# A change to a kernel

A Trainium2 kernel in raw Bass. Each change is traced through the code before it is run; then its result is given, and at the end why.

## The inputs

From the reference program:

~~~python
kernel_name = 'mk_cond_resid_d4_seqx_r4_4f458f'
~~~

The reference program's inputs, by name, type and shape:

~~~text
x: float32 [2, 1024, 256]
condB_zX: float32 [2]
condB_zY: float32 [2]
condB_zR: float32 [2]
itok_B_0_2: int32 [2]
itok_B_0_15: int32 [2]
fside_Bx8_0: float32 [2, 8]
condB_sharedgateprob: float32 [2]
L1_cond_W1: float32 [256, 64]
L1_cond_b1: float32 [64]
L1_cond_v: float32 [64]
L2_cond_fc1_w: float32 [1024, 256]
L2_cond_fc1_b: float32 [1024]
L2_cond_fc2_w: float32 [192, 1024]
L2_cond_fc2_b: float32 [192]
L2_cond_experts_w: float32 [16, 64, 1024]
L2_cond_experts_b: float32 [16, 64]
L3_cond_Wg: float32 [8, 256, 1024]
L3_cond_Wu: float32 [8, 256, 1024]
L3_cond_Wd: float32 [8, 1024, 256]
L3_cond_Sg: float32 [256, 1024]
L3_cond_Su: float32 [256, 1024]
L3_cond_Sd: float32 [1024, 256]
~~~

## The kernel

This version passes the check below. Parts that the changes do not touch are left out, as marked.

~~~python
import concourse.bass as bass
from concourse import mybir
from contextlib import ExitStack
def stencil_attention_experts(nc, x_rows, scalars, types, expert_ids, w1, b1, v, fc1_w, fc1_b, fc2_w, fc2_b,
                              experts_w, experts_b, moe_w, out):
    f32 = mybir.dt.float32
    f32r = mybir.dt.float32r
    i32 = mybir.dt.int32
    ALU = mybir.AluOpType
    ACT = mybir.ActivationFunctionType
    AX = mybir.AxisListType.X
    P = 128
    B, S = x_rows.shape[1:]
    D = x_rows.shape[0] - 2
    DC = D // P
    T = B * S
    TB = 512
    NT = T // TB
    NTB = S // TB
    A = w1.shape[1]
    F = fc1_b.shape[0] * fc1_b.shape[1]
    FC = F // P
    KC = S // P
    E = moe_w.shape[0]
    EG = E - 1
    WE = moe_w.shape[2]
    WQ = WE // NT
    PIECES = FC // 2
    WP = WQ // PIECES
    UP = DC * F
    SHARED = fc2_w.shape[2]
    NEG = -1e30
# ... lines 33 to 39 stand in the diff
        def sem(name):
            return ctx.enter_context(nc.semaphore(name))
        xT = sb("xT", [P, DC, T])
        x_hi = sb("x_hi", [P, DC, T], f32r)
        raw = sb("raw", [P, WE])
        w_hi = [sb("w_hi0", [P, WE], f32r)]
        w_lo = [sb("w_lo0", [P, WE], f32r)]
        ident = sb("ident", [P, P])
        ones = sb("ones", [P, P])
        NB = P + KC * KC + KC
        blend_src = sb("blend_src", [P, 3, NB])
        blend = sb("blend", [P, B, NB])
        same_chunk = sb("same_chunk", [P, KC, KC])
        sc_in = sb("sc_in", [P, scalars.shape[0]])
        type_i = sb("type_i", [P, B], i32)
        type_f = sb("type_f", [P, B])
        sel = sb("sel", [P, 3, B])
        ids = sb("ids", [1, B], i32)
        c0 = sb("c0", [P, B])
        neg_zr = sb("neg_zr", [P, B])
        one_less_sg = sb("one_less_sg", [P, B])
        gate = sb("gate", [P, E, NT])
        w1_sb = sb("w1_sb", [P, DC, A])
        b1_sb = sb("b1_sb", [A, 1])
        v_sb = sb("v_sb", [A, 1])
        v_wide = sb("v_wide", [A, P])
        table_probe = sb("table_probe", [A, 1])
        fc1_bias = sb("fc1_bias", [P, FC])
        out_bias = sb("out_bias", [P, B, DC])
        inner_max = sb("inner_max", [P, B, KC])
# ... lines 70 to 76 stand in the diff
        outer_sum = sb("outer_sum", [P, B, KC])
        recip = sb("recip", [P, B, KC])
        outer_w = sb("outer_w", [P, B, KC])
        outer_diag = sb("outer_diag", [P, B, KC, KC])
        ctx_sb = sb("ctx_sb", [KC, B, D])
        with ExitStack() as early:
            def eb(name, shape, dt=f32):
                return early.enter_context(nc.sbuf_tensor(name, shape, dt))
            nb_all = eb("nb_all", [P, DC, T])
            x_up = eb("x_up", [P, B, DC, S])
            x_dn = eb("x_dn", [P, B, DC, S])
            poly = eb("poly", [P, B, DC, S])
        x_nb = nb_all[:, :, T - S:T]
        x_tok = x_up[:, :, :, :].rearrange("p b c (h s) -> p b (c h) s", s=D)
        attn = x_dn[0:A, :, 0, :]
        probs = x_dn[:, :, 1, :].rearrange("p b (k l) -> p b k l", l=P)
        probs_t = poly[:, :, 0, :].rearrange("p b (k l) -> p b k l", l=P)
        outer_t = poly[0:KC, :, 1, :]
        x_lo = sb("x_lo", [P, DC, T], f32r)
        w_hi.append(sb("w_hi1", [P, WE], f32r))
        w_lo.append(sb("w_lo1", [P, WE], f32r))
        stage = sb("stage", [P, PAIR, TB])
        hidden = sb("hidden", [P, PAIR, TB])
        h_hi = sb("h_hi", [P, RING, TB], f32r)
        h_lo = sb("h_lo", [P, RING, TB], f32r)
        ps = ctx.enter_context(nc.psum_tensor("ps", [P, 8, TB], f32))
# ... lines 103 to 108 stand in the diff
        ids_in = sem("ids_in")
        w1_in = sem("w1_in")
        bias_in = sem("bias_in")
        x_in = [sem(f"x_in{b}") for b in range(B)]
        rows_in = [[sem(f"rows_in{b}_{h}") for h in range(NTB)] for b in range(B)]
        fc1_in = sem("fc1_in")
        fc_in = sem("fc_in")
        raw_in = [sem(f"raw_in{q}") for q in range(NT)]
        dve_step = sem("dve_step")
        coef_done = sem("coef_done")
        pool_step = sem("pool_step")
# ... lines 120 to 125 stand in the diff
        scores_ps = sem("scores_ps")
# ... lines 127 to 136 stand in the diff
        ctx_ps = sem("ctx_ps")
        ctx_done = sem("ctx_done")
        probs_scaled = sem("probs_scaled")
        outer_scaled = sem("outer_scaled")
        probst_ps = sem("probst_ps")
        probst_done = sem("probst_done")
        outert_ps = sem("outert_ps")
        outert_done = sem("outert_done")
        pooled_ps = sem("pooled_ps")
        x2_done = sem("x2_done")
        fc_hi_split = sem("fc_hi_split")
        fc_split = sem("fc_split")
        fc_up = sem("fc_up")
        gelu_done = sem("gelu_done")
        fc_h_ready = sem("fc_h_ready")
        down_done = sem("down_done")
        out_free = sem("out_free")
        x2_summed = sem("x2_summed")
        x2_hi_done = sem("x2_hi_done")
        fc_summed = sem("fc_summed")
        x3_hi_done = sem("x3_hi_done")
# ... lines 158 to 168 left out
        CUTS = [(0, TB + 8), (TB + 8, S)]
# ... lines 170 to 172 left out
        FCW = UP + FC * P * (1 + B)
        FCP = FC * P
        def fc2_cols(tile, b, c):
            at = FC2[b] if c == 0 else FC2B[b]
            return tile[:, at:at + FC * P].rearrange("p (k m) -> p k m", m=P)
        @block.sync
        def _(sp):
# ... lines 180 to 191 left out
            sp.dma_start(w1_sb[:, :, :], w1.rearrange("(c p) a -> p c a", p=P)).then_inc(w1_in, 16)
            sp.dma_start(b1_sb[:, :], b1.unsqueeze(1)).then_inc(w1_in, 16)
            sp.dma_start(v_sb[:, :], v.unsqueeze(1)).then_inc(w1_in, 16)
# ... lines 195 to 207 left out
            sp.wait_ge(fc_split, FCW // FCP)
# ... lines 209 to 216 left out
            for t in range(NT):
                sp.wait_ge(out_free, 1 + (E - 1) * NT + t + 1)
                sp.dma_start(out.rearrange("(c p) t -> p c t", p=P)[:, :, t * TB:(t + 1) * TB],
                             xT[:, :, t * TB:(t + 1) * TB]).then_inc(stored, 16)
            sp.wait_ge(stored, 16 * NT)
        @block.gpsimd
        def _(pool):
            nc.gpsimd.memset(ident[:, :], 0.0).then_inc(pool_step, 1)
            nc.gpsimd.memset(ones[:, :], 1.0).then_inc(pool_step, 1)
            nc.gpsimd.memset(same_chunk[:, :, :], 0.0).then_inc(pool_step, 1)
            nc.gpsimd.memset(blend_src[:, :, :], 0.0).then_inc(pool_step, 1)
            pool.wait_ge(pool_step, 4)
            masks = [blend_src[:, i, 0:P] for i in range(3)]
            flags = [blend_src[:, i, P:P + KC * KC].rearrange("p (k c) -> p k c", c=KC) for i in range(3)]
            counts = [blend_src[:, i, P + KC * KC:NB] for i in range(3)]
            def fill_where(tile, compare, fill, pattern, row):
                return nc.gpsimd.affine_select(out=tile, in_=tile, compare_op=compare, fill=fill, base=0,
                                               pattern=pattern, channel_multiplier=row)
            fill_where(ident[:, :], ALU.not_equal, 1.0, [[-1, P]], 1)
            fill_where(masks[0], ALU.is_ge, NEG, [[-1, P]], 1)
            fill_where(masks[1], ALU.is_ge, NEG, [[1, P]], -1)
            fill_where(masks[2], ALU.not_equal, NEG, [[-1, P]], 1)
            fill_where(flags[0], ALU.is_gt, NEG, [[1, KC], [-1, KC]], 0)
            fill_where(flags[1], ALU.is_gt, NEG, [[-1, KC], [1, KC]], 0)
            fill_where(flags[2], ALU.not_equal, NEG, [[1, KC], [-1, KC]], 0)
            fill_where(same_chunk[:, :, :], ALU.not_equal, 1.0, [[1, KC], [-1, KC]], 0)
            nc.gpsimd.iota(counts[0], [[P, KC]], base=1, channel_multiplier=1, allow_small_or_imprecise_dtypes=True)
            nc.gpsimd.iota(counts[1], [[-P, KC]], base=S, channel_multiplier=-1, allow_small_or_imprecise_dtypes=True)
            nc.gpsimd.memset(counts[2], float(S - 1)).then_inc(consts_done, 1)
            def rows_sum(b, h):
                s0, s1 = CUTS[h]
# ... lines 248 to 255 stand in the diff
                nc.gpsimd.tensor_tensor(w_lo[0][:, at:at + FCP], raw[:, at:at + FCP],
                                        w_hi[0][:, at:at + FCP].bitcast(f32), ALU.subtract).then_inc(fc_split, 1)
            rows_sum(1, 0)
            rows_sum(1, 1)
        @block.scalar
        def _(act):
            act.dma_start(sc_in[:, :], scalars.partition_broadcast(P)).then_inc(scal_in, 16)
            act.dma_start(type_i[:, :], types.partition_broadcast(P)).then_inc(types_in, 16)
            act.dma_start(ids[:, :], expert_ids.unsqueeze(0)).then_inc(ids_in, 16)
            def stencil_poly(b, h):
                s0, s1 = CUTS[h]
                act.wait_ge(x_in[b], 16)
                nc.scalar.activation(poly[:, b, :, s0:s1], xT[:, :, b * S + s0:b * S + s1], ACT.Identity,
                                     bias=c0[:, b:b + 1], scale=neg_zr[:, b:b + 1]).then_inc(poly_done, 1)
            def score_layer(b, h):
                act.wait_ge(attn_ps, b * NTB + h + 1)
                nc.scalar.activation(attn[:, b, h * TB:(h + 1) * TB], ps[0:A, 4 * b + h, :], ACT.Tanh,
# ... lines 273 to 297 stand in the diff
                    nc.scalar.activation(w_hi[0][:, i * FCP:(i + 1) * FCP], raw[:, i * FCP:(i + 1) * FCP],
                                         ACT.Copy).then_inc(fc_hi_split, 1)
            def x_high(tb, summed, done):
                for c in range(DC):
                    act.wait_ge(summed, DC * tb + c + 1)
                    nc.scalar.activation(x_hi[:, c, tb * TB:(tb + 1) * TB], xT[:, c, tb * TB:(tb + 1) * TB],
                                         ACT.Copy).then_inc(done, 1)
            act.wait_ge(coef_done, 1)
            stencil_poly(0, 0)
            stencil_poly(0, 1)
            act.dma_start(fc1_bias[:, :], fc1_b).then_inc(bias_in, 16)
            for b in range(B):
                act.dma_start(out_bias[:, b, 0:1], fc2_b[0:P].unsqueeze(1)).then_inc(bias_in, 16)
# ... lines 311 to 340 stand in the diff
            def weight_piece(slot, tb, i, n):
                at = tb * WQ + i * WP
                nc.scalar.activation(w_hi[slot][:, ds(at, WP)], raw[:, ds(at, WP)], ACT.Copy).then_inc(whi_done, 1)
            act.wait_ge(bias_in, 16 * (1 + 3 * B))
            for tb in range(NT):
                for k in range(FC):
                    n = FC * tb + k
                    act.wait_ge(fc_up, n + 1)
                    act.wait_ge(fc_h_ready, n + 1)
                    nc.scalar.activation(stage[:, n % PAIR, :], ps[:, n % PAIR, :], ACT.Gelu,
                                         bias=fc1_bias[:, k:k + 1]).then_inc(gelu_done, 1)
                    act.wait_ge(down_done, n + 1)
                    act.wait_ge(gelu_done, PAIR + n + 1)
                    nc.scalar.activation(h_hi[:, k % RING, :], stage[:, n % PAIR, :], ACT.Copy).then_inc(fc_hi_done, 1)
                    for stage_of_1 in between.get((tb, k), []):
                        stage_of_1()
                    if tb >= NTB:
                        at = (tb - NTB) * FC + k
                        if at == 0:
                            act.wait_ge(pooled_ps, NT)
                        act.wait_ge(raw_in[at // PIECES], 16)
                        weight_piece(1, at // PIECES, at % PIECES, 0)
            def expert_block(e, slot, tb, split):
                for k in range(FC):
# ... lines 365 to 367 left out
                    nc.scalar.activation(stage[:, k % PAIR, :], ps[:, PAIR_BANK[k % PAIR], :], ACT.Silu) \
# ... lines 369 to 371 left out
            x_high(NT - 1, fc_summed, x3_hi_done)
# ... lines 373 to 385 left out
        def _(dve):
            steps = [0]
            def link(ins):
                steps[0] += 1
                ins.then_inc(dve_step, 1)
                dve.wait_ge(dve_step, steps[0])
            def wide(ap, axis, shape):
                return ap.unsqueeze(axis).to_broadcast(shape)
            nc.vector.sem_inc(gelu_done, PAIR)
            nc.vector.sem_inc(fc_h_ready, PAIR)
            nc.vector.sem_inc(mul_done, PAIR)
            nc.vector.sem_inc(down_done, RING)
            nc.vector.sem_inc(out_free, 1)
            dve.wait_ge(scal_in, 16)
            link(nc.vector.tensor_tensor(c0[:, :], sc_in[:, ZX:ZX + B], sc_in[:, ZY:ZY + B], ALU.add))
            link(nc.vector.tensor_scalar(c0[:, :], c0[:, :], -2.0, 1.0, ALU.mult, ALU.add))
            link(nc.vector.tensor_tensor(c0[:, :], c0[:, :], sc_in[:, ZR:ZR + B], ALU.add))
            nc.vector.tensor_scalar(neg_zr[:, :], sc_in[:, ZR:ZR + B], -1.0, None, ALU.mult).then_inc(coef_done, 1)
            def gates():
                link(nc.vector.tensor_scalar(one_less_sg[:, :], sc_in[:, SG:SG + B], -1.0, 1.0, ALU.mult, ALU.add))
                for t in range(NT):
                    b = t // NTB
# ... lines 408 to 426 stand in the diff
                dve.wait_ge(poly_done, NTB * b + h + 1)
                link(nc.vector.tensor_tensor(part, part, xT[:, :, b * S + s0:b * S + s1], ALU.mult))
            def stencil_tokens(b, h):
                s0, s1 = CUTS[h]
                xb = xT[:, :, b * S:(b + 1) * S]
                dve.wait_ge(x_in[b], 16)
                if h == 0:
                    nc.vector.tensor_scalar(x_nb[:, :, 0:1], xb[:, :, 1:2], 2.0, None, ALU.mult) \
                      .then_inc(dve_step, 1)
                else:
                    nc.vector.tensor_scalar(x_nb[:, :, S - 1:S], xb[:, :, S - 2:S - 1], 2.0, None, ALU.mult) \
                      .then_inc(dve_step, 1)
                steps[0] += 1
                s0, s1 = max(s0, 1), min(s1, S - 1)
                link(nc.vector.tensor_tensor(x_nb[:, :, s0:s1], xb[:, :, s0 - 1:s1 - 1], xb[:, :, s0 + 1:s1 + 1],
                                             ALU.add))
            def stencil_rows(b, h):
                s0, s1 = CUTS[h]
                part = poly[:, b, :, s0:s1]
                dve.wait_ge(rows_summed, NTB * b + h + 1)
                link(nc.vector.scalar_tensor_tensor(part, x_up[:, b, :, s0:s1], sc_in[:, ZX + b:ZX + b + 1], part,
                                                    ALU.mult, ALU.add))
            def stencil_last(b, h):
                s0, s1 = h * TB, (h + 1) * TB
# ... lines 451 to 502 stand in the diff
                                               x_hi[:, c, at:at + TB].bitcast(f32), ALU.subtract)
            def pooled_added(tb):
                b, h = tb // NTB, tb % NTB
                dve.wait_ge(pooled_ps, tb + 1)
                for c in range(DC):
                    xs = xT[:, c, tb * TB:(tb + 1) * TB]
                    nc.vector.tensor_tensor(xs, xs, ps[:, 4 * b + 2 * c + h, :], ALU.add).then_inc(x2_summed, 1)
            def x2_low(tb):
                for c in range(DC):
                    dve.wait_ge(x2_hi_done, DC * tb + c + 1)
                    last = x_low(tb, c)
                last.then_inc(x2_done, 1)
            def x3_low(tb):
                for c in range(DC):
                    dve.wait_ge(x3_hi_done, DC * tb + c + 1)
                    last = x_low(tb, c)
                last.then_inc(x3_done, 1)
            stencil_tokens(0, 0)
            stencil_tokens(0, 1)
            stencil_square(0, 0)
            stencil_rows(0, 0)
            stencil_last(0, 0)
# ... lines 525 to 538 stand in the diff
            stencil_square(1, 0)
            stencil_square(1, 1)
            pooled_added(0)
            x2_low(0)
            pooled_added(1)
            x2_low(1)
            between = {(0, 0): [lambda: stencil_tokens(1, 0)],
                       (0, 1): [lambda: stencil_tokens(1, 1), lambda: stencil_rows(1, 0)],
# ... lines 547 to 558 stand in the diff
                       (2, 4): [lambda: x3_low(1)],
                       (3, 2): [lambda: x3_low(2)]}
            def weight_piece(slot, tb, i, done):
                at = tb * WQ + i * WP
                dve.wait_ge(whi_done, done)
                nc.vector.tensor_tensor(w_lo[slot][:, ds(at, WP)], raw[:, ds(at, WP)],
                                        w_hi[slot][:, ds(at, WP)].bitcast(f32), ALU.subtract).then_inc(wlo_done, 1)
            for tb in range(NT):
                b = tb // NTB
                for k in range(FC):
                    n = FC * tb + k
                    dve.wait_ge(fc_hi_done, n + 1)
                    nc.vector.tensor_tensor(h_lo[:, k % RING, :], stage[:, n % PAIR, :],
                                            h_hi[:, k % RING, :].bitcast(f32), ALU.subtract).then_inc(fc_h_ready, 1)
                    for stage_of_1 in between.get((tb, k), []):
                        stage_of_1()
                    if tb >= NTB:
                        at = (tb - NTB) * FC + k
                        weight_piece(1, at // PIECES, at % PIECES, at + 1)
                dve.wait_ge(down_done, RING + FC * (tb + 1))
                for c in range(DC):
                    xs = xT[:, c, tb * TB:(tb + 1) * TB]
                    nc.vector.scalar_tensor_tensor(xs, ps[:, FC_OUT + c, :], out_bias[:, b, c:c + 1], xs,
                                                   ALU.add, ALU.add).then_inc(fc_summed, 1)
            x3_low(NT - 1)
            def expert_block(e, slot, tb, split):
                for k in range(FC):
                    n = e * (NT * FC) + tb * FC + k
                    dve.wait_ge(silu_done, n + 1)
                    nc.vector.scalar_tensor_tensor(hidden[:, k % PAIR, :], stage[:, k % PAIR, :],
                                                   gate[:, ds(e, 1), ds(tb, 1)].rearrange("p e t -> p (e t)"),
                                                   ps[:, PAIR_BANK[k % PAIR] + 1, :], ALU.mult, ALU.mult) \
# ... lines 591 to 595 left out
                    nc.vector.tensor_tensor(h_lo[:, k % RING, :], hidden[:, k % PAIR, :],
                                            h_hi[:, k % RING, :].bitcast(f32), ALU.subtract).then_inc(h_ready, 1)
# ... lines 598 to 601 left out
                for c in range(DC):
                    xs = xT[:, c, ds(tb * TB, TB)]
                    last = nc.vector.tensor_tensor(xs, xs, ps[:, OUT + c, :], ALU.add)
                last.then_inc(out_free, 1)
            def expert(e, slot, split):
                with dve.Fori(0, NT) as tb:
                    expert_block(e, slot, tb, split)
            with dve.Fori(0, EG // 2) as pair:
                expert(pair * 2, 1, True)
                expert(pair * 2 + 1, 0, True)
            expert(EG, 1, False)
        @block.tensor
        def _(pe):
            def mm(out_ap, lhsT, rhs, first, last):
                return nc.tensor.matmul(out_ap, lhsT, rhs, start=first, stop=last)
            def score_layer(b, h):
                pe.wait_ge(x1_done, b * NTB + h + 1)
                for c in range(DC):
                    last = mm(ps[0:A, 4 * b + h, :], w1_sb[:, c, :], xT[:, c, b * S + h * TB:b * S + (h + 1) * TB],
# ... lines 621 to 710 stand in the diff
                mm(out_ap, wh, xl, False, False)
                return mm(out_ap, wl, xh, False, last)
            def up(tile_at, bank, k, tokens):
                for c in range(DC):
                    at = tile_at[1] + c * F + k * P
                    hi, lo = w_hi[tile_at[0]], w_lo[tile_at[0]]
                    last = split_mm(ps[:, bank, :], ((hi[:, at:at + P], lo[:, at:at + P]),
                                                     (x_hi[:, c, tokens], x_lo[:, c, tokens])), c == 0, c == DC - 1)
                return last
            def down(weights, bank, k):
                for c in range(DC):
                    wh, wl = weights(c, k)
                    last = split_mm(ps[:, bank + c, :], ((wh, wl), (h_hi[:, k % RING, :], h_lo[:, k % RING, :])),
                                    k == 0, k == FC - 1)
                return last
# ... lines 726 to 730 left out
            pe.wait_ge(fc_split, UP // FCP)
            for tb in range(NT):
                b = tb // NTB
                pe.wait_ge(x2_done, tb + 1)
                for kind, k in ORDER:
                    n = FC * tb + k
                    if kind == "up":
                        if n == 1:
                            pe.wait_ge(x2_summed, NT)
                        pe.wait_ge(gelu_done, n + 1)
                        up((0, 0), n % PAIR, k, ds(tb * TB, TB)).then_inc(fc_up, 1)
                        for stage_of_1 in between.get((tb, k), []):
                            stage_of_1()
                    else:
                        if k == 0:
                            pe.wait_ge(fc_split, UP // FCP + 2 + b)
                            if tb > 0:
                                pe.wait_ge(fc_summed, DC * tb)
                        pe.wait_ge(fc_h_ready, PAIR + n + 1)
                        last = down(lambda c, k: (fc2_cols(w_hi[0], b, c)[:, k, :], fc2_cols(w_lo[0], b, c)[:, k, :]),
                                    FC_OUT, k)
                        last.then_inc(down_done, 1)
# ... lines 753 to 755 left out
            def expert_block(e, slot, tb):
                def weights(c, k):
                    at = 2 * UP + k * D + c * P
                    return w_hi[slot][:, at:at + P], w_lo[slot][:, at:at + P]
                for kind, k in ORDER:
                    n = e * (NT * FC) + tb * FC + k
                    if kind == "up":
                        pe.wait_ge(mul_done, n + 1)
                        up((slot, 0), PAIR_BANK[k % PAIR], k, ds(tb * TB, TB))
                        up((slot, UP), PAIR_BANK[k % PAIR] + 1, k, ds(tb * TB, TB)).then_inc(up_done, 1)
# ... lines 766 to 780 left out
def kernel(x, condB_zX, condB_zY, condB_zR, itok_B_0_2, itok_B_0_15, fside_Bx8_0, condB_sharedgateprob,
# ... lines 782 to 787 left out
    P = 128
# ... lines 789 to 794 left out
    D = x.shape[2]
# ... lines 796 to 820 left out
    B, S, _ = x.shape
# ... lines 822 to 825 left out
~~~

## The check

Each version is built for the chip and then run in the instruction-level simulator with its race detector on. The run must end, and the outputs must be finite and agree with the reference within bounds. A version can fail by a data race, a semaphore race, a deadlock, NaN or inf, wrong values, a read of memory that it has not written, or a refusal by the build. The simulator fills memory that was never written with NaN and refuses most reads of bytes that still belong to an earlier tile.

## Change 1, to the kernel above

~~~diff
--- before.py
+++ after.py
@@ -33,7 +33,7 @@
     PAIR = 2
     RING = 4
     ds = bass.ds
-    WARM = [20, 3, 2, 8, 5]
+    WARM = [24, 0, 8, 2, 2]
     with ExitStack() as ctx:
         def sb(name, shape, dt=f32):
             return ctx.enter_context(nc.sbuf_tensor(name, shape, dt))
@@ -70,7 +70,7 @@
         chunk_max = sb("chunk_max", [P, B, KC])
         flagged = sb("flagged", [P, B, KC, KC])
         outer_max = sb("outer_max", [P, B, KC])
-        row_max = sb("row_max", [P, B, KC])
+        neg_row_max = sb("neg_row_max", [P, B, KC])
         exp_in = sb("exp_in", [P, B, KC * KC + KC])
         exp_out = sb("exp_out", [P, B, KC * KC + KC])
         denom = sb("denom", [P, B, KC])
@@ -103,6 +103,9 @@
         FC_OUT = 2
         OUT = 4
         PAIR_BANK = [0, 6]
+        TOK_BANK = [[2, 4], [6, 6]]
+        COL_BANK = 6
+        SUMS = slice(KC, KC + KC * KC)
         consts_done = sem("consts_done")
         scal_in = sem("scal_in")
         types_in = sem("types_in")
@@ -120,6 +123,7 @@
         rows_summed = sem("rows_summed")
         poly_done = sem("poly_done")
         v_done = sem("v_done")
+        masks_done = sem("masks_done")
         x1_done = sem("x1_done")
         attn_ps = sem("attn_ps")
         attn_done = sem("attn_done")
@@ -127,10 +131,10 @@
         cols_ps = sem("cols_ps")
         tok_ps = sem("tok_ps")
         tok_done = sem("tok_done")
-        scores_read = sem("scores_read")
+        maxima_done = sem("maxima_done")
         exps_asked = sem("exps_asked")
         exps_done = sem("exps_done")
-        probs_asked = sem("probs_asked")
+        row_max_done = sem("row_max_done")
         probs_done = sem("probs_done")
         outer_ps = sem("outer_ps")
         outer_read = sem("outer_read")
@@ -248,8 +252,32 @@
                 pool.wait_ge(rows_in[b][h], 32)
                 nc.gpsimd.tensor_tensor(x_up[:, b, :, s0:s1], x_up[:, b, :, s0:s1], x_dn[:, b, :, s0:s1],
                                         ALU.add).then_inc(rows_summed, 1)
+            pool_steps = [4]
+            def link(ins):
+                pool_steps[0] += 1
+                ins.then_inc(pool_step, 1)
+                pool.wait_ge(pool_step, pool_steps[0])
+            pool.wait_ge(types_in, 16)
+            link(nc.gpsimd.tensor_copy(type_f[:, :], type_i[:, :]))
+            for i in range(2):
+                link(nc.gpsimd.tensor_scalar(sel[:, i, :], type_f[:, :], float(i), None, ALU.is_equal))
+            link(nc.gpsimd.tensor_tensor(sel[:, 2, :], sel[:, 0, :], sel[:, 1, :], ALU.add))
+            link(nc.gpsimd.tensor_scalar(sel[:, 2, :], sel[:, 2, :], -1.0, 1.0, ALU.mult, ALU.add))
+            pool.wait_ge(consts_done, 1)
+            def blended_masks(b):
+                link(nc.gpsimd.tensor_scalar(blend[:, b, :], blend_src[:, 0, :], sel[:, 0, b:b + 1], None, ALU.mult))
+                for i in (1, 2):
+                    last = nc.gpsimd.scalar_tensor_tensor(blend[:, b, :], blend_src[:, i, :], sel[:, i, b:b + 1],
+                                                          blend[:, b, :], ALU.mult, ALU.add)
+                    if i == 1:
+                        link(last)
+                last.then_inc(masks_done, 1)
+            blended_masks(0)
             rows_sum(0, 0)
             rows_sum(0, 1)
+            pool.wait_ge(w1_in, 48)
+            nc.gpsimd.tensor_scalar(v_wide[:, :], ones[0:A, :], v_sb[:, 0:1], None, ALU.mult).then_inc(v_done, 1)
+            blended_masks(1)
             for i in range(FCW // FCP):
                 pool.wait_ge(fc_hi_split, i + 1)
                 at = i * FCP
@@ -273,25 +301,28 @@
                                      bias=b1_sb[:, 0:1]).then_inc(attn_done, 1)
             def tokens_out(b, r):
                 act.wait_ge(tok_ps, 2 * b + r + 1)
+                act.wait_ge(x1_done, NTB * (b + 1))
                 nc.scalar.activation(x_tok[:, b, r * KC // 2:(r + 1) * KC // 2, :].rearrange("p k d -> p (k d)"),
-                                     ps[:, 4 * b + 2:4 * b + 4, :].rearrange("p n t -> p (n t)"),
+                                     ps[:, TOK_BANK[b][r]:TOK_BANK[b][r] + 2, :].rearrange("p n t -> p (n t)"),
                                      ACT.Copy).then_inc(tok_done, 1)
             def outer_exps(b):
                 act.wait_ge(exps_asked, b + 1)
                 nc.scalar.activation(exp_out[:, b, :], exp_in[:, b, :], ACT.Exp).then_inc(exps_done, 1)
-            def inner_exps(b):
-                act.wait_ge(probs_asked, b + 1)
-                nc.scalar.activation(probs[:, b], probs[:, b], ACT.Exp).then_inc(probs_done, 1)
+            def inner_exps(b, h):
+                act.wait_ge(row_max_done, b + 1)
+                for k in range(h * KC // NTB, (h + 1) * KC // NTB):
+                    nc.scalar.activation(probs[:, b, k, :], probs[:, b, k, :], ACT.Exp,
+                                         bias=neg_row_max[:, b, k:k + 1],
+                                         accum_out=denom[:, b, k:k + 1]).then_inc(probs_done, 1)
             def context_out(b):
                 act.wait_ge(ctx_ps, b + 1)
                 nc.scalar.activation(ctx_sb[:, b, :], ps[0:KC, 4 * b + 3, 0:D], ACT.Copy).then_inc(ctx_done, 1)
-            def transposed_out(b):
-                act.wait_ge(probst_ps, b + 1)
-                nc.scalar.activation(probs_t[:, b].rearrange("p k l -> p (k l)"),
-                                     ps[:, 4 * b:4 * b + 2, :].rearrange("p n t -> p (n t)"),
-                                     ACT.Copy).then_inc(probst_done, 1)
-                act.wait_ge(outert_ps, b + 1)
-                nc.scalar.activation(outer_t[:, b, :], ps[0:KC, 4 * b + 2:4 * b + 4, :].rearrange("p n t -> p (n t)"),
+            def transposed_out(b, h):
+                act.wait_ge(probst_ps, NTB * b + h + 1)
+                nc.scalar.activation(probs_t[:, b, h * KC // NTB:(h + 1) * KC // NTB, :].rearrange("p k l -> p (k l)"),
+                                     ps[:, 4 * b + h, :], ACT.Copy).then_inc(probst_done, 1)
+                act.wait_ge(outert_ps, NTB * b + h + 1)
+                nc.scalar.activation(outer_t[:, b, h * TB:(h + 1) * TB], ps[0:KC, 4 * b + 2 + h, :],
                                      ACT.Copy).then_inc(outert_done, 1)
             def fc_weights(first, last):
                 for i in range(first, last):
@@ -311,30 +342,34 @@
                 act.dma_start(out_bias[0:SHARED - P, b, 1:2], fc2_b[P:SHARED].unsqueeze(1)).then_inc(bias_in, 16)
             act.wait_ge(w1_in, 48)
             score_layer(0, 0)
+            tokens_out(0, 0)
             score_layer(0, 1)
-            tokens_out(0, 0)
+            tokens_out(0, 1)
             act.wait_ge(fc1_in, 16)
             fc_weights(0, 2)
-            tokens_out(0, 1)
+            inner_exps(0, 0)
+            outer_exps(0)
+            inner_exps(0, 1)
             act.wait_ge(fc_in, 16 * (1 + 2 * B))
-            fc_weights(2, FCW // FCP)
-            outer_exps(0)
-            inner_exps(0)
+            fc_weights(2, 4)
+            context_out(0)
+            transposed_out(0, 0)
+            transposed_out(0, 1)
+            nc.scalar.activation(table_probe[:, :], b1_sb[:, :], ACT.Gelu)
+            x_high(0, x2_summed, x2_hi_done)
+            fc_weights(4, FCW // FCP)
             stencil_poly(1, 0)
             stencil_poly(1, 1)
-            context_out(0)
-            transposed_out(0)
-            nc.scalar.activation(table_probe[:, :], b1_sb[:, :], ACT.Gelu)
-            x_high(0, x2_summed, x2_hi_done)
             x_high(1, x2_summed, x2_hi_done)
             between = {(0, 5): [lambda: score_layer(1, 0)],
                        (0, 6): [lambda: score_layer(1, 1)],
                        (0, 7): [lambda: tokens_out(1, 0)],
                        (1, 0): [lambda: tokens_out(1, 1)],
-                       (1, 2): [lambda: x_high(0, fc_summed, x3_hi_done)],
-                       (1, 3): [lambda: outer_exps(1), lambda: inner_exps(1)],
+                       (1, 2): [lambda: x_high(0, fc_summed, x3_hi_done), lambda: inner_exps(1, 0)],
+                       (1, 3): [lambda: outer_exps(1), lambda: inner_exps(1, 1)],
                        (1, 4): [lambda: context_out(1)],
-                       (1, 7): [lambda: transposed_out(1), lambda: x_high(2, x2_summed, x2_hi_done)],
+                       (1, 7): [lambda: transposed_out(1, 0), lambda: transposed_out(1, 1),
+                                lambda: x_high(2, x2_summed, x2_hi_done)],
                        (2, 1): [lambda: x_high(3, x2_summed, x2_hi_done)],
                        (2, 3): [lambda: x_high(1, fc_summed, x3_hi_done)],
                        (3, 1): [lambda: x_high(2, fc_summed, x3_hi_done)]}
@@ -408,19 +443,6 @@
                     link(nc.vector.tensor_scalar(gate[:, 0:EG, t], sc_in[:, GP + b * EG:GP + (b + 1) * EG],
                                                  one_less_sg[:, b:b + 1], None, ALU.mult))
                     link(nc.vector.tensor_copy(gate[:, EG:E, t], sc_in[:, SG + b:SG + b + 1]))
-            def masks():
-                dve.wait_ge(types_in, 16)
-                link(nc.vector.tensor_copy(type_f[:, :], type_i[:, :]))
-                for i in range(2):
-                    link(nc.vector.tensor_scalar(sel[:, i, :], type_f[:, :], float(i), None, ALU.is_equal))
-                link(nc.vector.tensor_tensor(sel[:, 2, :], sel[:, 0, :], sel[:, 1, :], ALU.add))
-                link(nc.vector.tensor_scalar(sel[:, 2, :], sel[:, 2, :], -1.0, 1.0, ALU.mult, ALU.add))
-                dve.wait_ge(consts_done, 1)
-                for b in range(B):
-                    link(nc.vector.tensor_scalar(blend[:, b, :], blend_src[:, 0, :], sel[:, 0, b:b + 1], None, ALU.mult))
-                    for i in (1, 2):
-                        link(nc.vector.scalar_tensor_tensor(blend[:, b, :], blend_src[:, i, :], sel[:, i, b:b + 1],
-                                                            blend[:, b, :], ALU.mult, ALU.add))
             def stencil_square(b, h):
                 s0, s1 = CUTS[h]
                 part = poly[:, b, :, s0:s1]
@@ -451,52 +473,61 @@
                 nc.vector.scalar_tensor_tensor(xT[:, :, b * S + s0:b * S + s1], x_nb[:, :, s0:s1],
                                                sc_in[:, ZY + b:ZY + b + 1], poly[:, b, :, s0:s1],
                                                ALU.mult, ALU.add).then_inc(x1_done, 1)
-            KL = [P, KC, P]
             KK = [P, KC, KC]
             def mask_of(b):
                 return blend[:, b, 0:P]
             def flag_of(b):
                 return blend[:, b, P:P + KC * KC].rearrange("p (k c) -> p k c", c=KC)
-            def scores_of(b):
-                return ps[:, 4 * b:4 * b + 2, :].rearrange("p n (k l) -> p (n k) l", l=P)
-            def masked_scores(b):
-                dve.wait_ge(scores_ps, b + 1)
-                link(nc.vector.tensor_tensor(probs[:, b], scores_of(b), wide(mask_of(b), 1, KL), ALU.add))
-            def chunk_maxima(b):
-                nc.vector.tensor_reduce(chunk_max[:, b, :], scores_of(b), AX, ALU.max).then_inc(scores_read, 1)
+            def half(h):
+                return slice(h * KC // NTB, (h + 1) * KC // NTB)
+            def scores_of(b, h):
+                return ps[:, 4 * b + h, :].rearrange("p (k l) -> p k l", l=P)
+            def masked_scores(b, h):
+                dve.wait_ge(scores_ps, NTB * b + h + 1)
+                link(nc.vector.tensor_tensor(probs[:, b, half(h)], scores_of(b, h),
+                                             wide(mask_of(b), 1, [P, KC // NTB, P]), ALU.add))
+            def maxima(b, h):
+                nc.vector.tensor_reduce(chunk_max[:, b, half(h)], scores_of(b, h), AX, ALU.max) \
+                  .then_inc(maxima_done, 1)
+                nc.vector.tensor_reduce(inner_max[:, b, half(h)], probs[:, b, half(h)], AX, ALU.max) \
+                  .then_inc(maxima_done, 1)
             def row_maxima(b):
-                link(nc.vector.tensor_reduce(inner_max[:, b, :], probs[:, b], AX, ALU.max))
-                dve.wait_ge(scores_read, b + 1)
+                dve.wait_ge(maxima_done, 2 * NTB * (b + 1))
                 link(nc.vector.tensor_tensor(flagged[:, b], flag_of(b), wide(chunk_max[:, b, :], 1, KK), ALU.add))
                 link(nc.vector.tensor_reduce(outer_max[:, b, :], flagged[:, b], AX, ALU.max))
-                link(nc.vector.tensor_tensor(row_max[:, b, :], inner_max[:, b, :], outer_max[:, b, :], ALU.max))
+                link(nc.vector.tensor_tensor(neg_row_max[:, b, :], inner_max[:, b, :], outer_max[:, b, :], ALU.max))
+                nc.vector.tensor_scalar(neg_row_max[:, b, :], neg_row_max[:, b, :], -1.0, None, ALU.mult) \
+                  .then_inc(row_max_done, 1)
             def outer_exponents(b):
                 dve.wait_ge(cols_ps, b + 1)
                 ex = exp_in[:, b, 0:KC * KC].rearrange("p (c k) -> p c k", k=KC)
                 link(nc.vector.tensor_tensor(ex, flag_of(b).rearrange("p k c -> p c k"),
-                                             wide(ps[:, 4 * b + 2, 0:KC], 2, KK), ALU.add))
+                                             wide(ps[:, COL_BANK, 0:KC], 2, KK), ALU.add))
                 link(nc.vector.tensor_tensor(ex, ex, wide(outer_max[:, b, :], 1, KK), ALU.subtract))
-                nc.vector.tensor_tensor(exp_in[:, b, KC * KC:], outer_max[:, b, :], row_max[:, b, :],
-                                        ALU.subtract).then_inc(exps_asked, 1)
-            def inner_exponents(b):
-                nc.vector.tensor_tensor(probs[:, b], probs[:, b], wide(row_max[:, b, :], 2, KL),
-                                        ALU.subtract).then_inc(probs_asked, 1)
+                dve.wait_ge(row_max_done, b + 1)
+                nc.vector.tensor_tensor(exp_in[:, b, KC * KC:], outer_max[:, b, :], neg_row_max[:, b, :],
+                                        ALU.add).then_inc(exps_asked, 1)
             def denominators(b):
-                dve.wait_ge(probs_done, b + 1)
-                link(nc.vector.tensor_reduce(denom[:, b, :], probs[:, b], AX, ALU.add))
                 dve.wait_ge(outer_ps, b + 1)
-                nc.vector.tensor_tensor(outer_sum[:, b, :], exp_out[:, b, KC * KC:], ps[:, 4 * b + 2, KC:2 * KC],
-                                        ALU.mult).then_inc(outer_read, 1)
+                nc.vector.tensor_reduce(outer_sum[:, b, :], ps[:, COL_BANK, SUMS].rearrange("p (c k) -> p k c", k=KC),
+                                        AX, ALU.add).then_inc(outer_read, 1)
                 dve.wait_ge(outer_read, b + 1)
+                link(nc.vector.tensor_tensor(outer_sum[:, b, :], outer_sum[:, b, :], exp_out[:, b, KC * KC:],
+                                             ALU.mult))
+                dve.wait_ge(probs_done, KC * (b + 1))
                 link(nc.vector.tensor_tensor(denom[:, b, :], denom[:, b, :], outer_sum[:, b, :], ALU.add))
                 link(nc.vector.tensor_tensor(denom[:, b, :], denom[:, b, :], blend[:, b, P + KC * KC:], ALU.mult))
                 link(nc.vector.reciprocal(recip[:, b, :], denom[:, b, :]))
             def scaled_weights(b):
-                nc.vector.tensor_tensor(probs[:, b], probs[:, b], wide(recip[:, b, :], 2, KL), ALU.mult) \
-                  .then_inc(probs_scaled, 1)
+                def own(h):
+                    nc.vector.tensor_tensor(probs[:, b, half(h)], probs[:, b, half(h)],
+                                            wide(recip[:, b, half(h)], 2, [P, KC // NTB, P]), ALU.mult) \
+                      .then_inc(probs_scaled, 1)
+                own(0)
                 link(nc.vector.tensor_tensor(outer_w[:, b, :], exp_out[:, b, KC * KC:], recip[:, b, :], ALU.mult))
                 nc.vector.tensor_tensor(outer_diag[:, b], same_chunk[:, :, :], wide(outer_w[:, b, :], 2, KK),
                                         ALU.mult).then_inc(outer_scaled, 1)
+                own(1)
             def x_low(tb, c):
                 at = tb * TB
                 return nc.vector.tensor_tensor(x_lo[:, c, at:at + TB], xT[:, c, at:at + TB],
@@ -525,14 +556,12 @@
             stencil_square(0, 1)
             stencil_rows(0, 1)
             stencil_last(0, 1)
-            dve.wait_ge(w1_in, 48)
-            nc.vector.tensor_scalar(v_wide[:, :], ones[0:A, :], v_sb[:, 0:1], None, ALU.mult).then_inc(v_done, 1)
-            masks()
-            masked_scores(0)
-            chunk_maxima(0)
+            dve.wait_ge(masks_done, 1)
+            for h in range(NTB):
+                masked_scores(0, h)
+                maxima(0, h)
             row_maxima(0)
             outer_exponents(0)
-            inner_exponents(0)
             denominators(0)
             scaled_weights(0)
             gates()
@@ -547,12 +576,11 @@
                        (0, 2): [lambda: stencil_last(1, 0)],
                        (0, 3): [lambda: stencil_rows(1, 1)],
                        (0, 4): [lambda: stencil_last(1, 1)],
-                       (1, 0): [lambda: masked_scores(1), lambda: chunk_maxima(1)],
-                       (1, 1): [lambda: row_maxima(1)],
-                       (1, 2): [lambda: outer_exponents(1), lambda: inner_exponents(1)],
+                       (1, 0): [lambda: masked_scores(1, 0), lambda: maxima(1, 0)],
+                       (1, 1): [lambda: masked_scores(1, 1), lambda: maxima(1, 1), lambda: row_maxima(1)],
+                       (1, 2): [lambda: outer_exponents(1)],
                        (1, 3): [lambda: x3_low(0)],
-                       (1, 4): [lambda: denominators(1)],
-                       (1, 5): [lambda: scaled_weights(1)],
+                       (1, 5): [lambda: denominators(1), lambda: scaled_weights(1)],
                        (1, 7): [lambda: pooled_added(2), lambda: x2_low(2)],
                        (2, 1): [lambda: pooled_added(3)],
                        (2, 2): [lambda: x2_low(3)],
@@ -621,90 +649,89 @@
                               c == 0, c == DC - 1)
                 last.then_inc(attn_ps, 1)
             def to_tokens(b, r):
-                if r == 1:
+                if r == 1 and TOK_BANK[b][1] == TOK_BANK[b][0]:
                     pe.wait_ge(tok_done, 2 * b + 1)
                 for k in range(KC // 2):
                     for c in range(DC):
                         at = k * D + c * P
                         s0 = b * S + (r * KC // 2 + k) * P
-                        last = nc.tensor.transpose(ps[:, 4 * b + 2 + at // TB, at % TB:at % TB + P],
+                        last = nc.tensor.transpose(ps[:, TOK_BANK[b][r] + at // TB, at % TB:at % TB + P],
                                                    xT[:, c, s0:s0 + P], ident[:, :])
                 last.then_inc(tok_ps, 1)
-            def scores(b):
-                pe.wait_ge(attn_done, NTB * (b + 1))
-                for h in range(NTB):
-                    last = mm(ps[:, 4 * b + h, :], v_wide[:, :], attn[:, b, h * TB:(h + 1) * TB], True, True)
-                last.then_inc(scores_ps, 1)
+            def scores(b, h):
+                pe.wait_ge(attn_done, NTB * b + h + 1)
+                mm(ps[:, 4 * b + h, :], v_wide[:, :], attn[:, b, h * TB:(h + 1) * TB], True, True) \
+                  .then_inc(scores_ps, 1)
             def score_columns(b):
-                pe.wait_ge(tok_done, 2 * b + 2)
+                if COL_BANK in TOK_BANK[b]:
+                    pe.wait_ge(tok_done, 2 * b + 2)
                 for k in range(KC):
-                    last = mm(ps[:, 4 * b + 2, k:k + 1], attn[:, b, k * P:(k + 1) * P], v_sb[:, 0:1], True, True)
+                    last = mm(ps[:, COL_BANK, k:k + 1], attn[:, b, k * P:(k + 1) * P], v_sb[:, 0:1], True, True)
                 last.then_inc(cols_ps, 1)
             def outer_sums(b):
                 pe.wait_ge(exps_done, b + 1)
-                for c in range(KC):
-                    last = mm(ps[:, 4 * b + 2, KC:2 * KC], ones[:, :], exp_out[:, b, c * KC:(c + 1) * KC],
-                              c == 0, c == KC - 1)
-                last.then_inc(outer_ps, 1)
+                mm(ps[:, COL_BANK, SUMS], ones[:, :], exp_out[:, b, 0:KC * KC], True, True).then_inc(outer_ps, 1)
+                pe.wait_ge(tok_done, 2 * b + 2)
                 for c in range(KC):
                     last = mm(ps[0:KC, 4 * b + 3, 0:D], exp_out[:, b, c * KC:(c + 1) * KC], x_tok[:, b, c, :],
                               c == 0, c == KC - 1)
                 last.then_inc(ctx_ps, 1)
-            def weights_transposed(b):
-                pe.wait_ge(probs_scaled, b + 1)
-                for k in range(KC):
-                    at = k * P
-                    last = nc.tensor.transpose(ps[:, 4 * b + at // TB, at % TB:at % TB + P], probs[:, b, k, :],
-                                               ident[:, :])
+            def weights_transposed(b, h):
+                pe.wait_ge(probs_scaled, NTB * b + h + 1)
+                for i in range(KC // NTB):
+                    last = nc.tensor.transpose(ps[:, 4 * b + h, i * P:(i + 1) * P],
+                                               probs[:, b, h * KC // NTB + i, :], ident[:, :])
                 last.then_inc(probst_ps, 1)
-                pe.wait_ge(outer_scaled, b + 1)
-                pe.wait_ge(ctx_done, b + 1)
-                for k in range(KC):
-                    at = k * P
-                    last = nc.tensor.transpose(ps[0:KC, 4 * b + 2 + at // TB, at % TB:at % TB + P],
-                                               outer_diag[:, b, k, :], ident[:, :])
+                if h == 0:
+                    pe.wait_ge(outer_scaled, b + 1)
+                    pe.wait_ge(ctx_done, b + 1)
+                for i in range(KC // NTB):
+                    last = nc.tensor.transpose(ps[0:KC, 4 * b + 2 + h, i * P:(i + 1) * P],
+                                               outer_diag[:, b, h * KC // NTB + i, :], ident[:, :])
                 last.then_inc(outert_ps, 1)
             def pooled(b, h):
-                pe.wait_ge(probst_done, b + 1)
-                pe.wait_ge(outert_done, b + 1)
+                pe.wait_ge(probst_done, NTB * b + h + 1)
+                pe.wait_ge(outert_done, NTB * b + h + 1)
                 for c in range(DC):
                     bank = ps[:, 4 * b + 2 * c + h, :]
-                    mm(bank, ctx_sb[:, b, c * P:(c + 1) * P], outer_t[:, b, h * TB:(h + 1) * TB], True, False)
                     for i in range(TB // P):
                         k = h * (TB // P) + i
-                        last = mm(bank[:, i * P:(i + 1) * P], x_tok[:, b, k, c * P:(c + 1) * P],
-                                  probs_t[:, b, k, :], False, i == TB // P - 1)
+                        mm(bank[:, i * P:(i + 1) * P], x_tok[:, b, k, c * P:(c + 1) * P], probs_t[:, b, k, :],
+                           True, False)
+                    last = mm(bank, ctx_sb[:, b, c * P:(c + 1) * P], outer_t[:, b, h * TB:(h + 1) * TB], False, True)
                 last.then_inc(pooled_ps, 1)
-            pe.wait_ge(w1_in, 48)
             pe.wait_ge(consts_done, 1)
             def keep_warm(n):
                 for _ in range(n):
                     mm(ps[:, 7, 0:P], ident[:, :], ident[:, :], True, True)
             pe.wait_ge(x_in[0], 16)
             keep_warm(WARM[0])
+            pe.wait_ge(w1_in, 48)
             score_layer(0, 0)
             to_tokens(0, 0)
             keep_warm(WARM[1])
+            pe.wait_ge(v_done, 1)
+            scores(0, 0)
             score_layer(0, 1)
-            pe.wait_ge(v_done, 1)
+            to_tokens(0, 1)
+            scores(0, 1)
+            score_columns(0)
             keep_warm(WARM[2])
-            scores(0)
-            to_tokens(0, 1)
-            score_columns(0)
+            outer_sums(0)
             keep_warm(WARM[3])
-            outer_sums(0)
-            weights_transposed(0)
+            weights_transposed(0, 0)
             keep_warm(WARM[4])
+            weights_transposed(0, 1)
             pooled(0, 0)
             pooled(0, 1)
             between = {(0, 4): [lambda: score_layer(1, 0)],
                        (0, 6): [lambda: score_layer(1, 1)],
                        (0, 7): [lambda: to_tokens(1, 0)],
-                       (1, 0): [lambda: scores(1)],
+                       (1, 0): [lambda: scores(1, 0), lambda: scores(1, 1)],
                        (1, 1): [lambda: to_tokens(1, 1)],
                        (1, 2): [lambda: score_columns(1)],
                        (1, 4): [lambda: outer_sums(1)],
-                       (1, 7): [lambda: weights_transposed(1)]}
+                       (1, 7): [lambda: weights_transposed(1, 0), lambda: weights_transposed(1, 1)]}
             def split_mm(out_ap, parts, first, last):
                 (wh, wl), (xh, xl) = parts
                 mm(out_ap, wh, xh, first, False)
~~~

### Trace

1. Hunks in order.
 - WARM counts altered (bank 7 matmuls on PE).
 - `row_max` renamed `neg_row_max`, [P, B, KC].
 - New constants TOK_BANK [[2,4],[6,6]], COL_BANK 6, SUMS columns 8..71.
 - New semaphores `masks_done`, `maxima_done`, `row_max_done`; `scores_read` and `probs_asked` go.
 - Pool: takes over type_f, sel, blend and v_wide, with a `link` on `pool_step`.
 - ACT helpers: tokens_out gains an `x1_done` wait and new banks; inner_exps goes per chunk with bias and accum_out; transposed_out is halved.
 - ACT order: fc_weights split 0-2, 2-4, 4-end; context_out, transposed_out and x_high(0) now stand before stencil_poly(1, 0) and (1, 1).
 - DVE: masks() removed; scores, maxima and scaling halved; denominators read bank 6.
 - DVE call sites and `between` altered.
 - PE: to_tokens, scores, score_columns, outer_sums, weights_transposed and pooled altered; call order altered.

2. Sizes. The call sites give B = 2, NT = 4, NTB = 2, S = 1024, KC = 8, FC = 8 and DC = 2 (D = 256 fits x_tok's two halves). SUMS is 8..72, 64 columns, inside one 512-column bank.

3. Pool block. `pool_steps = [4]` follows `pool.wait_ge(pool_step, 4)`, and only the four memsets precede, so link waits for 5, 6 and on. type_f, sel and blend are all in SBUF; Pool touches no PSUM here. `blend_src` is complete at `pool.wait_ge(consts_done, 1)`, since each core's earlier share precedes the last memset on the same partitions. `blended_masks(0)` links its first two operations, and its last carries masks_done; DVE waits `masks_done, 1`. For b = 1 no DVE wait on masks_done 2 is printed. Is blend[:, 1] ordered before masked_scores(1, 0)? Pool issues blended_masks(1) before the fc_split loop, and PE waits `fc_split, UP // FCP` before the FC loop. That is a chain through Pool's order of completion; the Trainium skill says each core finishes its share before the next instruction, so fc_split follows. The chain exists in value terms.

4. v_wide. It needs `ones` (pool_step 4) and v_sb (`w1_in, 48`). PE waits `v_done, 1` before scores(0, 0). Nothing in Pool's earlier work waits on PE, so no cycle arises there.

5. tokens_out(0, 0) now precedes score_layer(0, 1) on ACT and waits `x1_done, 2`. Can DVE reach stencil_last(0, 1) without ACT? It needs poly_done 2 (stencil_poly(0, 0) and (0, 1), already issued) and rows_summed 2 from Pool. It can. x_tok's first half covers x_up[:, 0, 0, :] whole, and stencil_rows(0, 1) was linked before stencil_last(0, 1), so the overwrite is ordered.

6. Banks for b = 0. Tokens use 2, 3 and 4, 5; columns use 6; warm uses 7; scores use 0, 1. outer_sums writes bank 6 after `exps_done, 1`, which follows exps_asked, itself after DVE's linked read of bank 6. ctx in bank 3 waits `tok_done, 2`. weights_transposed(0, 0) writes bank 0 after probs_scaled, behind `maxima_done, 4`; bank 2 after `ctx_done, 1`. Bank 3 at h = 1 is behind the same ctx_done. pooled(0, 0) writes banks 0 and 2 after probst_done 1 and outert_done 1. These are ordered.

7. Softmax data. ACT's in-place Exp waits `row_max_done, 1`, behind all four maxima, so inner_max's reads of probs are done. denom comes from accum_out, and DVE waits `probs_done, KC * (b + 1)` = 8. The sign holds: bias is -row_max, and outer_max + neg_row_max is the old difference. outer_sum as exp(outer_max − row_max) times the column sum also matches the old form.

8. pooled's flags. For a bank, four matmuls i = 0..3 each write 128 columns with `True, False`, then the context matmul writes all 512 with `False, True`. The Trainium skill's PSUM page says a first_mm clears the written bits of the whole 2 KiB bank on the quadrants written. After i = 3 only columns 384..511 have their bits set. Columns 0..383 are then overwritten by the context matmul, and the inner term is lost. The old order opened once with the context matmul and accumulated after. On a chip this is a wrong-value fault.

9. ACT order against DVE. ACT after transposed_out(0, 1) reads:
 `x_high(0, x2_summed, x2_hi_done)`, `fc_weights(4, FCW // FCP)`, `stencil_poly(1, 0)`.
 x_high(0) at c = 0 does `act.wait_ge(summed, DC * tb + c + 1)`, that is x2_summed ≥ 1. Who raises x2_summed? Only `pooled_added`, on DVE.

10. DVE's printed, unchanged lines after gates() are `stencil_square(1, 0)`, `stencil_square(1, 1)`, `pooled_added(0)`. The hunk holding gates() ends at old line 538, and stencil_square(1, 0) follows directly; no hunk moves it. stencil_square(1, 0) does `dve.wait_ge(poly_done, NTB * b + h + 1)` = 3. poly_done stands at 2 after stencil_poly(0, 0) and (0, 1). The third increment is stencil_poly(1, 0) on ACT.

11. Does any other path break it? ACT is held at x2_summed 0 < 1, DVE at poly_done 2 < 3. Pool and PE increment neither in the printed lines; the primed increments at DVE's start cover gelu_done, fc_h_ready, mul_done, down_done and out_free only. Some sync lines are left out, but they issue DMAs, whose increments are multiples of 16 and belong to other semaphores. Before the change stencil_poly(1, 0) and (1, 1) stood ahead of x_high(0), so the wait could be met. Now each queue waits on an instruction behind the other's wait.

12. Weighing. The cycle between ACT and DVE is certain on every schedule. The lost accumulation of step 8 happens earlier in time on PE, but on a chip it is silent. No earlier race was found in the first batch's chain. The forecast is a deadlock.

Verdict before the run: it deadlocks (chance of passing: 2 in 100).

### Result

The version was refused by the build.

~~~text
ValueError: I-213: Engine Pool is invalid for TensorScalarPtr instruction. Must be DVE. A scalar_tensor_tensor runs only on the Vector engine (DVE), and the compiler refuses the program. Use nc.vector.scalar_tensor_tensor
  line 850, in kernel: stencil_attention_experts(nc, *args)
  line 226, in stencil_attention_experts: @block.gpsimd
  line 275, in _: blended_masks(0)
  line 270, in blended_masks: last = nc.gpsimd.scalar_tensor_tensor(blend[:, b, :], blend_src[:, i, :], sel[:, i, b:b + 1],
~~~

## Trying a fix

The build stops in `blended_masks(0)`: change 1 moved the mask blend from DVE to Pool and kept `scalar_tensor_tensor`, which the message allows on DVE only. It is the only such call in the Pool block. The repair has to form the same product and sum on Pool: a `tensor_scalar` with pointer `sel`, a form the builder accepted just before, then a `tensor_tensor`. The product needs a place: `blend[:, 1, :]` is free while b = 0 is built, and `blend_src[:, i, :]` has its last use at the last b. Since that scratch is reused, b = 1 waits on `masks_done`. Behind the refusal stand the faults of steps 8 and 10, so only i = 0 opens each pooled bank, and DVE's `stencil_square(1, ...)` calls follow the pooled additions.

~~~diff
--- before.py
+++ after.py
@@ -266,8 +266,10 @@
             pool.wait_ge(consts_done, 1)
             def blended_masks(b):
+                pool.wait_ge(masks_done, b)
                 link(nc.gpsimd.tensor_scalar(blend[:, b, :], blend_src[:, 0, :], sel[:, 0, b:b + 1], None, ALU.mult))
                 for i in (1, 2):
-                    last = nc.gpsimd.scalar_tensor_tensor(blend[:, b, :], blend_src[:, i, :], sel[:, i, b:b + 1],
-                                                          blend[:, b, :], ALU.mult, ALU.add)
+                    part = blend[:, b + 1, :] if b + 1 < B else blend_src[:, i, :]
+                    link(nc.gpsimd.tensor_scalar(part, blend_src[:, i, :], sel[:, i, b:b + 1], None, ALU.mult))
+                    last = nc.gpsimd.tensor_tensor(blend[:, b, :], blend[:, b, :], part, ALU.add)
                     if i == 1:
                         link(last)
@@ -566,10 +568,10 @@
             scaled_weights(0)
             gates()
-            stencil_square(1, 0)
-            stencil_square(1, 1)
             pooled_added(0)
             x2_low(0)
             pooled_added(1)
             x2_low(1)
+            stencil_square(1, 0)
+            stencil_square(1, 1)
             between = {(0, 0): [lambda: stencil_tokens(1, 0)],
                        (0, 1): [lambda: stencil_tokens(1, 1), lambda: stencil_rows(1, 0)],
@@ -698,5 +700,5 @@
                         k = h * (TB // P) + i
                         mm(bank[:, i * P:(i + 1) * P], x_tok[:, b, k, c * P:(c + 1) * P], probs_t[:, b, k, :],
-                           True, False)
+                           i == 0, False)
                     last = mm(bank, ctx_sb[:, b, c * P:(c + 1) * P], outer_t[:, b, h * TB:(h + 1) * TB], False, True)
                 last.then_inc(pooled_ps, 1)
~~~

Pool now runs only `tensor_scalar` and `tensor_tensor` for the blend, with no new space and every dependent step waited for. ACT reaches `stencil_poly(1, ...)` once `pooled_added(0)` has run, so the cycle opens. In each pooled bank i = 1 to 3 overwrite cleared bits and the context matmul adds. The remaining risk is a second refusal of a Pool instruction, or a race in the many rearranged banks and waits, some beside left-out lines. Chance of passing: 73 in 100.

The patched version passed the check.

The run confirms that the build accepts the blend as `tensor_scalar` plus `tensor_tensor` on Pool; the patched version was not run on a chip. The patch cures the refusal and keeps the blend off DVE. The hunks for steps 8 and 10 were not tested alone. DVE gives up doing batch 1's squares before `pooled_added(0)`; moving the two `stencil_poly(1, ...)` calls ahead of `x_high(0, ...)` on ACT would also open that cycle.

## Why change 1 failed

The deciding rule comes from the build's message: `scalar_tensor_tensor` runs only on the Vector engine. Before the change the same call stood in `masks()` as `nc.vector.scalar_tensor_tensor`, and that engine is what protected it. The rule is about the engine that issues the operation, so operands in SBUF and correct waits do not help.

On a chip. The build refuses this version, so no program exists and nothing reaches a chip.

The trace in hindsight. Step 3 left out the deciding question. It checked "type_f, sel and blend are all in SBUF; Pool touches no PSUM here", counted semaphores, and never asked whether Pool takes each moved operation. Memory legality was allowed to stand for engine legality. The diff shows the move plainly, from the removed `masks()` to the added block on `nc.gpsimd`, and all other printed uses of that operation are on `nc.vector`. With the engine rule known, that line decides the case before any run.

Step 12 ranked a deadlock first, but a refusal by the build precedes every run. The cycle of steps 9 to 11 and the lost accumulation of step 8 follow from the printed code. Neither was run by itself: the patched version mends both together with the refusal, so its pass does not show what either would have done alone.

To carry over. When a change moves compute instructions from the Vector engine to Pool, check each operation by name against what Pool accepts, not only its operands' memory; here `scalar_tensor_tensor` runs only on the Vector engine. Weigh that before any fault that needs a running program.
